# A change to a kernel

A Trainium2 kernel in raw Bass. Each change is traced through the code before it is run; then its result is given, and at the end why.

## The inputs

From the reference program:

~~~python
kernel_name = 'mk_prb_d1_jaxref_r8_b2efb3'
~~~

The reference program's inputs, by name, type and shape:

~~~text
L0_attn_x: float32 [8, 1024, 128]
L0_attn_ln_w: float32 [128]
L0_attn_ln_b: float32 [128]
L0_attn_W_in: float32 [772, 128]
L0_attn_conv_w: float32 [512, 4]
L0_attn_conv_b: float32 [512]
L0_attn_dt_bias: float32 [4]
L0_attn_A_log: float32 [4]
L0_attn_D: float32 [4]
L0_attn_rms_w: float32 [256]
L0_attn_W_out: float32 [128, 256]
L0_ffn_kernel_router_DE: float32 [128, 8]
L0_ffn_kernel_gating_EDF: float32 [8, 128, 256]
L0_ffn_kernel_up_EDF: float32 [8, 128, 256]
L0_ffn_kernel_down_EFD: float32 [8, 256, 128]
~~~

## The kernel

This version passes the check below. Parts that the changes do not touch are left out, as marked.

~~~python
from contextlib import ExitStack
import concourse.bass as bass
from concourse import mybir
F32 = mybir.dt.float32
F32R = mybir.dt.float32r
BF16 = mybir.dt.bfloat16
I32 = mybir.dt.int32
ALU = mybir.AluOpType
ACT = mybir.ActivationFunctionType
AX = mybir.AxisListType.X
P = 128
NB, SEQ, D = 8, 1024, 128
NT = NB * SEQ // P
NH, HD = 4, 64
DI = NH * HD
NS = 128
CONV = DI + 2 * NS
TAPS = 4
PADW = 4
SW = SEQ + PADW
GT = 512
GC = GT // P
NG = NB * SEQ // GT
SC = SEQ // P
NCT = CONV // P
NAT = NCT + DI // P
XT0, BT, CT, ZT0 = 0, 2, 3, 4
ORDER = (BT, CT, XT0, XT0 + 1, ZT0, ZT0 + 1)
HALO = TAPS - 1
E, F = 8, 256
K = 2
ROUTE = E + NH
PS = 2 * P
MP = K * NT * P // PS + E
ROW = D + 4
R = 4
EPS = 1e-5
EXP_FLOOR = -104.0
MASKED = -1.0e30
def program(nc, x, ln_w, ln_b, w_in_t, w_dt, conv_w, conv_b, dt_bias, a_log, d_skip, rms_w, w_out_t,
            router, gate_w, up_w, down_w, out):
    ctx = ExitStack()
    with ctx:
        def sb(name, shape, dt=F32):
            return ctx.enter_context(nc.sbuf_tensor(name, shape, dt))
        def sem(name):
            return ctx.enter_context(nc.semaphore(name))
        bank = [ctx.enter_context(nc.psum_tensor(f"bank{i}", [P, 512], F32)) for i in range(8)]
        slots_d = nc.dram_tensor("slots_d", (MP * PS, ROW), F32, kind="Internal").ap()
        moe_d = nc.dram_tensor("moe_d", (K * NT * P, D), F32, kind="Internal").ap()
        cs_d = nc.dram_tensor("cs_d", (2, NT * NH * P), F32, kind="Internal").ap()
        ncs_d = nc.dram_tensor("ncs_d", (2 * NH, NT, P), F32, kind="Internal").ap()
        x_sb = sb("x_sb", [P, NT, D])
        xw_hi = sb("xw_hi", [P, NB * SW], F32R)
        xw_lo = sb("xw_lo", [P, NB * SW], F32R)
        act = sb("act", [P, 2 * NAT * GT])
        raw = sb("raw", [P, NAT * GT])
# ... lines 58 to 80 left out
        mean, var, r1, q_in, sq2, r12, nm, t_a, t_b, ssq, nmr1 = (tok[:, i, :] for i in range(11))
# ... lines 82 to 91 left out
        xdt = sb("xdt", [P, 2, DI])
# ... lines 93 to 95 left out
        y_sb = sb("y_sb", [P, 2, DI])
        yd_sb = sb("yd_sb", [P, DI])
        yg = sb("yg", [P, 2, DI])
        sq = sb("sq", [P, 2, DI])
        state = sb("state", [P, DI])
        state_k = sb("state_k", [P, DI])
        rows = sb("rows", [P, R, K, ROW])
        slot_st = sb("slot_st", [P, R, K], I32)
        w_raw, wo_raw = act[:, 2048:2816], act[:, 2816:3072].rearrange("p (j d) -> p j d", j=2)
        proj = raw[:, 0:NCT * (HALO + GT)].rearrange("p (i n) -> p i n", i=NCT)
        route_sb = raw[:, 2048:2048 + NT * ROUTE].rearrange("p (t c) -> p t c", c=ROUTE)
        xn2 = [m_sb[:, u, :] for u in range(2)]
        xt_g = [l_sb[:, u, :] for u in range(2)]
# ... lines 109 to 120 left out
        eid_f = raw[:, 1220:1220 + MP]
        tokid = raw[:, 1360:1360 + NT].bitcast(I32)
        rev_i = raw[:, 1424:1432].bitcast(I32)
        ddr0 = raw[:, 1440:1440 + 2 * NH * P // 2]
        ym = [raw[:, r * 2 * D:(r + 1) * 2 * D] for r in range(R)]
        ht = [raw[:, (2 * R + u * 4) * P:(2 * R + u * 4 + 4) * P] for u in range(2)]
        gu_sb = act[:, 0:E * 2 * F]
        dn_sb = act[:, E * 2 * F:E * 2 * F + 2 * E * D]
        ld_w, ld_moe_w, st_zero, st_cs, st_out = (sem(n) for n in ("ld_w", "ld_moe_w", "st_zero", "st_cs", "st_out"))
        scatters = sem("scatters")
        ld_x = [sem(f"ld_x{i}") for i in range(8)]
        ld_dd = [sem(f"ld_dd{i}") for i in range(2)]
        scat = [sem(f"scat{i}") for i in range(R)]
        ld_slot = [sem(f"ld_slot{i}") for i in range(R)]
        st_moe = [sem(f"st_moe{i}") for i in range(R)]
        ld_sum = [sem(f"ld_sum{i}") for i in range(2)]
        st_sum = [sem(f"st_sum{i}") for i in range(2)]
        pool_chain, consts, w_hi_done, wdt_done, lnb_done, dtb_ps, wdve_done = (sem(n) for n in (
            "pool_chain", "consts", "w_hi_done", "wdt_done", "lnb_done", "dtb_ps", "wdve_done"))
        dve_chain, act_chain = sem("dve_chain"), sem("act_chain")
        var_done, sq_r1, q_done, sq_q, norm_done = (sem(n) for n in ("var_done", "sq_r1", "q_done", "sq_q", "norm_done"))
        a_xn, a_tp, a_xt, a_xw, a_hi, a_lo, a_rt, a_rs = (sem(n) for n in (
            "a_xn", "a_tp", "a_xt", "a_xw", "a_hi", "a_lo", "a_rt", "a_rs"))
# ... lines 144 to 148 left out
        proj_ps, proj_done, halo_done, tap0_done, taps_done, silu_done, gate_silu = (sem(n) for n in (
            "proj_ps", "proj_done", "halo_done", "tap0_done", "taps_done", "silu_done", "gate_silu"))
        (dd_done, l_done, front_done, b_done, m_done, xdt_done, xde_done, mid_done, yo_done, y_done, keep_done,
         state_done, yt_done, skip_done, gate_done, sq_done, o_done, o_kept, row_done, xn_done) = (sem(n) for n in (
            "dd_done", "l_done", "front_done", "b_done", "m_done", "xdt_done", "xde_done", "mid_done", "yo_done",
            "y_done", "keep_done", "state_done", "yt_done", "skip_done", "gate_done", "sq_done", "o_done", "o_kept",
            "row_done", "xn_done"))
        (xt_done, xts_done, gu_done, silu_m, h_done, ht_done, hts_done, id_done, out_done, ym_done) = (
            sem(n) for n in ("xt_done", "xts_done", "gu_done", "silu_m", "h_done", "ht_done", "hts_done", "id_done",
                             "out_done", "ym_done"))
        ms_done, rms_sq, rms_done, resid_done, moe_sum, part_done, total_done = (sem(n) for n in (
            "ms_done", "rms_sq", "rms_done", "resid_done", "moe_sum", "part_done", "total_done"))
        def heads_b(t, n):
            return t[:, n, :].unsqueeze(2).broadcast_to([P, NH, HD])
        def by_head(t):
            return t.rearrange("p (h c) -> p h c", h=NH)
        def tile_ix(nn):
            return bass.ds(nn, 1)
        def heads_b2(t, nn):
            return t[:, tile_ix(nn), :].rearrange("p a h -> p (a h)").unsqueeze(2).broadcast_to([P, NH, HD])
        def store_sum(sp, k):
            sp.wait_ge(total_done, k + 1)
            o = (k % 2) * 3072
            sp.dma_start(out[:, 8 * k:8 * k + 8, :].rearrange("p t d -> p (t d)"), act[:, o:o + 1024])\
                .then_inc(st_sum[k % 2], 16)
        block = ctx.enter_context(nc.Block())
        def over_sequences(eng, body):
            body(0)
            with eng.Fori(1, NB - 1) as b:
                body(b)
            body(NB - 1)
        def over_pairs(eng, stages):
            lags = [lag for _, lag in stages]
            lo = 1 + -(-max(lags) // R)
            hi = (MP + min(lags)) // R
            def turn(m, checked):
                for r in range(R):
                    for fn, lag in stages:
                        if not checked or 0 <= m * R + r - lag < MP:
                            fn(m + (r - lag) // R, (r - lag) % R)
            for m in range(lo):
                turn(m, True)
            with eng.Fori(lo, hi) as m:
                turn(m, False)
            for m in range(hi, -(-(MP + max(lags)) // R)):
                turn(m, True)
        def is_first(m):
            return isinstance(m, int) and m <= 0
        def is_last(b):
            return isinstance(b, int) and b == NB - 1
        def group_act(g):
            return act[:, (g % 2) * NAT * GT:(g % 2 + 1) * NAT * GT].rearrange("p (t n) -> p t n", n=GT)
        def in_group(j):
            return slice((j % GC) * P, (j % GC + 1) * P)
        @block.sync
        def _(sp):
            for i in range(8):
                sp.dma_start(x_sb[:, 8 * i:8 * i + 8, :], x[:, 8 * i:8 * i + 8, :]).then_inc(ld_x[i], 16)
            for dst, src in ((cols[:, 0:1], ln_w), (cols[:, 1:2], ln_b), (cols[:, 2:6], conv_b), (cols[:, 6:8], d_skip),
                             (cols[:, 8:10], rms_w), (w_raw, w_in_t), (wdt_sb[:, :], w_dt), (rdt_w[:, 0:E], router),
                             (wo_raw, w_out_t), (dtb_in, dt_bias.broadcast_to([P, NH])),
                             (alog_in, a_log.broadcast_to([P, NH])), (taps[:, :, :], conv_w)):
                sp.dma_start(dst, src).then_inc(ld_w, 16)
            sp.wait_ge(consts, 1)
            for i in range(8):
                n = MP * PS // P // 8
                sp.dma_start(slots_d[i * n * P:(i + 1) * n * P, :].rearrange("(t p) c -> p t c", p=P),
                             rows[:, 0, 0, :].unsqueeze(1).broadcast_to([P, n, ROW])).then_inc(st_zero, 16)
            sp.wait_ge(csp_done, 4)
            for hl in range(2):
                sp.dma_start(cs_d[hl].rearrange("(k p l) -> p k l", p=P, l=P),
                             csp[:, hl, :, :].bitcast(F32)).then_inc(st_cs, 16)
                for k in range(2):
                    nt = NT // 2
                    for h in range(NH):
                        sp.dma_start(ncs_d[hl * NH + h, k * nt:(k + 1) * nt, :],
                                     csp[h:P:NH, 2 + hl, k, :].bitcast(F32)).then_inc(st_cs, 16)
            sp.wait_ge(st_cs, 16 * 2 * (1 + 2 * NH))
            sp.wait_ge(wdve_done, 1)
            def dd_loads(b):
                for i in range(SC // 2):
                    if not (is_first(b) and i < 2):
                        sp.wait_ge(dd_done, b * SC + 2 * i - 2)
                    n = b * SC + 2 * i
                    sp.dma_start(dd_l[0:8, i % 2, :, :].bitcast(F32), ncs_d[:, bass.ds(n, 2), :])\
                        .then_inc(ld_dd[i % 2], 16)
                    sp.dma_start(dd_r[8:10, i % 2, :].bitcast(F32), cs_d[:, bass.ds(n * NH * P, 2 * NH * P)])\
                        .then_inc(ld_dd[i % 2], 16)
            over_sequences(sp, dd_loads)
            sp.wait_ge(gate_done, NT)
            sp.wait_ge(mid_done, NT)
            sp.dma_start(gu_sb.rearrange("p (e g f) -> p e g f", e=E, g=2)[:, :, 0, :],
                         gate_w.rearrange("e d f -> d e f")).then_inc(ld_moe_w, 16)
            sp.dma_start(gu_sb.rearrange("p (e g f) -> p e g f", e=E, g=2)[:, :, 1, :],
                         up_w.rearrange("e d f -> d e f")).then_inc(ld_moe_w, 16)
            sp.dma_start(dn_sb.rearrange("p (j d) -> p j d", d=D),
                         down_w.rearrange("e (j p) d -> p (e j) d", p=P)).then_inc(ld_moe_w, 16)
            for r in range(R):
                sp.wait_ge(scat[r], 16 * K * NT // R)
            def slot_load(m, r):
                if not is_first(m):
                    sp.wait_ge(id_done, (m - 1) * R + r + 1)
                sp.dma_start(rows[:, r, :, :], slots_d[bass.ds((m * R + r) * PS, PS), :]
                             .rearrange("(p c) v -> p c v", c=2)).then_inc(ld_slot[r], 16)
            over_pairs(sp, [(slot_load, 0)])
            for r in range(R):
                sp.wait_ge(st_moe[r], 16 * 2 * MP // R)
            for k in range(8):
                if k >= 2:
                    sp.wait_ge(st_sum[k % 2], 16 * (k // 2))
                    sp.wait_ge(total_done, k - 1)
                o = (k % 2) * 3072
                sp.dma_start(act[:, o:o + 1024], x[:, 8 * k:8 * k + 8, :].rearrange("p t d -> p (t d)"))\
                    .then_inc(ld_sum[k % 2], 16)
                for c in range(K):
                    sp.dma_start(act[:, o + 1024 * (c + 1):o + 1024 * (c + 2)].rearrange("p (t d) -> p t d", d=D),
                                 moe_d[(c * NT + 8 * k) * P:(c * NT + 8 * k + 8) * P, :]
                                 .rearrange("(t p) d -> p t d", p=P)).then_inc(ld_sum[k % 2], 16)
                if k >= 1:
                    store_sum(sp, k - 1)
            store_sum(sp, 7)
            for u in range(2):
                sp.wait_ge(st_sum[u], 16 * 4)
        @block.gpsimd
        def _(pool):
            n = [0]
            def chain(ins):
                n[0] += 1
                ins.then_inc(pool_chain, 1)
                pool.wait_ge(pool_chain, n[0])
# ... lines 279 to 303 left out
            pool.wait_ge(norm_done, 2)
            pool.wait_ge(st_zero, 16 * 8)
            pool.wait_ge(slots_done, 1)
            def inputs_to_end(nn, u):
                pool.wait_ge(xdt_done, nn + 1)
                nc.gpsimd.tensor_tensor(by_head(xde[:, u, :]), by_head(xdt[:, u, :]), heads_b2(e_end, nn),
                                        ALU.mult).then_inc(xde_done, 1)
            def prepare_rows(b, j):
# ... lines 312 to 315 left out
                nc.gpsimd.tensor_copy(rows[:, r, :, D:D + 2],
                                      meta[:, tile_ix(nn), :, :].rearrange("p a k v -> p (a k) v")).then_inc(row_done, 1)
                nc.gpsimd.tensor_copy(slot_st[:, r, :],
                                      slot_i[:, tile_ix(nn), :].rearrange("p a k -> p (a k)")).then_inc(row_done, 1)
                pool.wait_ge(xn_done, nn + 1)
                pool.sem_inc(scatters, 1)
                nc.gpsimd.tensor_copy(rows[:, r, 1, 0:D], rows[:, r, 0, 0:D]).then_inc(row_done, 1)
                pool.wait_ge(row_done, 3 * (nn + 1))
                pool.sem_inc(scatters, 1)
            def scatter(r, c):
                nc.gpsimd.indirect_dma_start(
                    out=slots_d, out_offset=bass.IndirectOffsetOnAxis(ap=slot_st[:, r, c:c + 1], axis=0),
                    in_=rows[:, r, c, :], in_offset=None).then_inc(scat[r], 16)
# ... lines 329 to 342 left out
            def moe_scatter(m, r):
                pool.wait_ge(id_done, m * R + r + 1)
                pool.wait_ge(ym_done, m * R + r + 1)
                pool.sem_inc(scatters, 1)
                for c in range(2):
                    nc.gpsimd.indirect_dma_start(
                        out=moe_d, out_offset=bass.IndirectOffsetOnAxis(ap=slot_st[:, r, c:c + 1], axis=0),
                        in_=ym[r][:, c * D:(c + 1) * D], in_offset=None,
                        bounds_check=K * NT * P - 1, oob_is_err=False).then_inc(st_moe[r], 16)
            over_pairs(pool, [(moe_scatter, 0)])
            for k in range(8):
                o = (k % 2) * 3072
                pool.wait_ge(ld_sum[k % 2], 48 * (k // 2 + 1))
                nc.gpsimd.tensor_tensor(act[:, o + 1024:o + 2048], act[:, o + 1024:o + 2048],
                                        act[:, o + 2048:o + 3072], ALU.add).then_inc(moe_sum, 1)
        @block.scalar
        def _(act_e):
            A = nc.scalar.activation
            n = [0]
            def chain(ins):
                n[0] += 1
                ins.then_inc(act_chain, 1)
                act_e.wait_ge(act_chain, n[0])
# ... lines 366 to 368 left out
            A(sq2, q_in, ACT.Sqrt).then_inc(sq_q, 1)
            act_e.wait_ge(ld_w, 16 * 12)
            A(a_pos, alog_in, ACT.Exp).then_inc(a_exp, 1)
            A(w_hi[:, :], w_raw, ACT.Copy).then_inc(w_hi_done, 1)
            for i in range(2):
                A(wo_sb[:, i, :], wo_raw[:, i, :], ACT.Copy, scale=rms_c[:, i:i + 1]).then_inc(w_hi_done, 1)
            def group(it):
                for u in range(2):
                    g = it * 2 + u
                    act_e.wait_ge(a_tp, g + 1)
                    if not is_first(it):
                        act_e.wait_ge(a_rt, g - 1)
                        act_e.wait_ge(a_lo, g - 1)
                    A(xt_g[u], bank[u][:, :], ACT.Copy).then_inc(a_xt, 1)
                    A(xwf[u], bank[u][:, :], ACT.Identity, bias=lnb_c, scale=lnw_c).then_inc(a_xw, 1)
                    act_e.wait_ge(sq_q, 1)
                    act_e.wait_ge(a_xw, g + 1)
                    A(xw_hi[:, bass.ds(it * SW + PADW + u * GT, GT)], xwf[u], ACT.Copy).then_inc(a_hi, 1)
            group(0)
            with act_e.Fori(1, NB) as it:
                group(it)
            act_e.wait_ge(dabs, 1)
            A(th[2], th[1], ACT.Exp, scale=-1.0).then_inc(dexp, 1)
            act_e.wait_ge(cs_copied, 2)
            A(e_cs[:, :, :], cs_sb[:, :, :], ACT.Exp).then_inc(e_done, 1)
# ... lines 394 to 402 left out
            act_e.wait_ge(norm_done, 2)
            act_e.wait_ge(st_zero, 16 * 8)
            act_e.wait_ge(slots_done, 1)
            act_e.wait_ge(eid_done, 1)
            def keep_proj(g6, i, par):
                act_e.wait_ge(proj_ps, g6 + i + 1)
                t = ORDER[i]
                A(proj[:, t, HALO:] if t < NCT else group_act(par)[:, t, :], bank[0][:, :], ACT.Copy)\
                    .then_inc(proj_done, 1)
            def tap0(g6, i, par):
                act_e.wait_ge(proj_done, g6 + i + 1)
                t = ORDER[i]
                A(group_act(par)[:, t, :], proj[:, t, HALO:], ACT.Identity, bias=cb_c[:, t:t + 1],
                  scale=taps[:, t, HALO:]).then_inc(tap0_done, 1)
            def halo(g, par):
                src = proj[:, :, GT:] if par else xw_hi[:, 0:HALO].bitcast(F32).unsqueeze(1).broadcast_to([P, NCT, HALO])
                A(proj[:, :, 0:HALO], src, ACT.Copy).then_inc(halo_done, 1)
                act_e.wait_ge(halo_done, g + 1)
            def silu(g, par):
                act_e.wait_ge(taps_done, (g + 1) * NCT * HALO)
                act_e.wait_ge(proj_done, (g + 1) * NAT)
                conv, gate = (act[:, (par * NAT + t) * GT:(par * NAT + t + n) * GT]
                              for t, n in ((0, NCT), (NCT, NAT - NCT)))
                A(conv, conv, ACT.Silu).then_inc(silu_done, 1)
                A(gate, gate, ACT.Silu).then_inc(gate_silu, 1)
            def decays(nn, u):
                act_e.wait_ge(dd_done, nn + 1)
                A(l_sb[:, u, :], bank[2][:, :], ACT.Exp).then_inc(l_done, 1)
# ... lines 431 to 437 left out
            def row(nn, r, uses):
                act_e.wait_ge(norm_done, 2)
                if uses is not None:
                    act_e.wait_ge(scat[r], 16 * K * uses)
                t = tile_ix(nn)
                A(rows[:, r, 0, 0:D], x_sb[:, t, :].rearrange("p a d -> p (a d)"), ACT.Identity,
                  bias=nmr1[:, t], scale=r1[:, t]).then_inc(xn_done, 1)
            def keep_out(nn):
                act_e.wait_ge(norm_done, 2)
                act_e.wait_ge(o_done, nn + 1)
                act_e.wait_ge(xn_done, nn + 1)
                A(x_sb[:, tile_ix(nn), :].rearrange("p a d -> p (a d)"), bank[7][:, 0:D], ACT.Copy)
                A(ssq[:, tile_ix(nn)], bank[7][:, D:D + 1], ACT.Copy).then_inc(o_kept, 1)
            def square(nn, u):
                act_e.wait_ge(gate_done, nn + 1)
                A(sq[:, u, :], yg[:, u, :], ACT.Square).then_inc(sq_done, 1)
            def sequence(b):
# ... lines 455 to 474 left out
                        tap0(g6, 2, 1 - g)
                    row(nn, j % R, None if first and j < R else b * 2 + j // R)
                    if more and q < 3:
                        keep_proj(g6, 2 * q + 1, 1 - g)
                    if more and q < 2:
                        tap0(g6, 2 * q + 1, 1 - g)
            over_sequences(act_e, sequence)
            keep_out(NT - 4)
            keep_out(NT - 3)
            for n_ in (NT - 2, NT - 1):
                square(n_, n_ % 2)
            for n_ in (NT - 2, NT - 1):
                keep_out(n_)
            act_e.wait_ge(ms_done, 1)
            A(t_b, t_a, ACT.Sqrt).then_inc(rms_sq, 1)
            def silu_pair(m, r):
                act_e.wait_ge(gu_done, m * R + r + 1)
                for c in range(2):
                    a = A(l_sb[:, r % 2, c * F:(c + 1) * F], bank[2 + 2 * (r % 2) + c][:, 0:F], ACT.Silu)
                a.then_inc(silu_m, 1)
            def hidden_keep(m, r):
                act_e.wait_ge(ht_done, m * R + r + 1)
                A(ht[r % 2], bank[6 + r % 2][:, :], ACT.Copy).then_inc(hts_done, 1)
            over_pairs(act_e, [(silu_pair, 1), (hidden_keep, 2)])
            act_e.wait_ge(rms_done, 1)
            for k in range(8):
                act_e.wait_ge(ld_sum[k % 2], 48 * (k // 2 + 1))
                for i in range(8):
                    t, o = 8 * k + i, (k % 2) * 3072 + i * D
                    A(act[:, o:o + D], act[:, o:o + D], ACT.Identity, bias=nmr1[:, t:t + 1],
                      scale=r12[:, t:t + 1]).then_inc(resid_done, 1)
        @block.tensor
        def _(pe):
            mm = nc.tensor.matmul
            pe.wait_ge(lnb_done, 1)
            mm(bank[7][:, 0:NH], lnb_b[:, :], wdt_sb[:, :], start=True, stop=True).then_inc(dtb_ps, 1)
            pe.wait_ge(wdt_done, 1)
            pe.wait_ge(consts, 2)
# ... lines 513 to 534 left out
            mm(bank[7][:, 0:256], upper[:, :], adt, start=True, stop=True)
            mm(bank[7][:, 256:512], ones[:, :], adt, start=True, stop=True).then_inc(cs_ps, 1)
            pe.wait_ge(cs_copied, 2)
            csf = cs_sb[:, :, :].rearrange("p t h -> p (t h)")
# ... lines 539 to 542 left out
            mm(bank[4][:, :], strict_b[:, :], ohf, start=True, stop=True)
            mm(bank[5][:, :], ones_b[:, :], ohf, start=True, stop=True).then_inc(rank_ps, 1)
            pe.wait_ge(wdve_done, 1)
            pe.wait_ge(w_hi_done, 3)
            for done in (a_hi, a_xt, a_xw, a_rs):
                pe.wait_ge(done, NG)
            pe.wait_ge(a_lo, NG)
            def project(b, half, g6, i):
                if not (isinstance(g6, int) and g6 + i < 1):
# ... lines 552 to 558 left out
            def exponents(b, j):
                nn, pr, o = b * SC + j, (j // 2) % 2, j % 2
                pe.wait_ge(ld_dd[pr], 32 * (b * 2 + j // 4 + 1))
                if not (is_first(b) and j < 1):
                    pe.wait_ge(l_done, nn)
                mm(bank[2][:, :], dd_l[:, pr, o, :], dd_r[:, pr, o * NH * P:(o + 1) * NH * P], start=True, stop=False)
                mm(bank[2][:, :], ident_b[:, :], mask_b[:, :].unsqueeze(1).broadcast_to([P, NH, P]),
                   start=False, stop=True).then_inc(dd_done, 1)
            def front(b, j):
                if j % GC == 0:
                    pe.wait_ge(silu_done, b * 2 + j // GC + 1)
                ab, cs, fb = group_act(j // GC), in_group(j), bank[3 + j % 2]
                mm(fb[:, 0:P], ab[:, BT, cs], ab[:, CT, cs], start=True, stop=True)
                for i, t in enumerate((XT0, XT0 + 1, BT)):
                    tp = nc.tensor.transpose(fb[:, (i + 1) * P:(i + 2) * P], ab[:, t, cs], ident[:, :])
                tp.then_inc(front_done, 1)
            def middle(b, j):
# ... lines 576 to 584 left out
                if j:
                    mm(bank[5][:, DI:2 * DI], group_act(j // GC)[:, CT, in_group(j)], state[:, :], start=True, stop=True)
                mm(bank[6][:, 0:DI], b_sb[:, u, :], xde[:, u, :], start=True, stop=True).then_inc(mid_done, 1)
            def turn_y(nn, u, early):
                pe.wait_ge(y_done, nn + 1)
                if not early:
                    pe.wait_ge(skip_done, nn)
                for c in range(2):
                    tp = nc.tensor.transpose(bank[1][:, c * P:(c + 1) * P], y_sb[:, u, c * P:(c + 1) * P], ident[:, :])
                tp.then_inc(yt_done, 1)
            def project_out(nn, u, early):
                pe.wait_ge(sq_done, nn + 1)
                if not early:
                    pe.wait_ge(o_kept, nn)
                for c in range(2):
                    mm(bank[7][:, 0:D], yg[:, u, c * P:(c + 1) * P], wo_sb[:, c, :], start=(c == 0), stop=(c == 1))
                for c in range(2):
                    m = mm(bank[7][:, D:D + 1], sq[:, u, c * P:(c + 1) * P], ones[:, 0:1], start=(c == 0),
                           stop=(c == 1))
                m.then_inc(o_done, 1)
# ... lines 605 to 632 left out
            over_sequences(pe, sequence)
            project_out(NT - 3, (NT - 3) % 2, False)
            turn_y(NT - 1, (NT - 1) % 2, False)
            project_out(NT - 2, (NT - 2) % 2, False)
            project_out(NT - 1, (NT - 1) % 2, False)
            pe.wait_ge(o_kept, NT)
            pe.wait_ge(ld_moe_w, 48)
            def expert(m, r):
                return pe.value_load(eid[0:1, bass.ds(m * R + r, 1)], min_val=0, max_val=E - 1)
            def gate_up(m, r):
                ex = expert(m, r)
                pe.wait_ge(xts_done, m * R + r + 1)
                for c in range(2):
                    gu = mm(bank[2 + 2 * (r % 2) + c][:, :], xdt[:, r % 2, c * P:(c + 1) * P],
                            gu_sb[:, bass.ds(ex * (2 * F), 2 * F)], start=True, stop=True)
                gu.then_inc(gu_done, 1)
            def turn_x(m, r):
                pe.wait_ge(ld_slot[r], 16 * (m + 1))
                for c in range(2):
                    tp = nc.tensor.transpose(bank[0][:, c * P:(c + 1) * P], rows[:, r, c, 0:D], ident[:, :])
                tp.then_inc(xt_done, 1)
            def turn_h(m, r):
                pe.wait_ge(h_done, m * R + r + 1)
                for i in range(4):
                    tp = nc.tensor.transpose(bank[6 + r % 2][:, i * P:(i + 1) * P], m_sb[:, r % 2, i * P:(i + 1) * P],
                                             ident[:, :])
                tp.then_inc(ht_done, 1)
            def down(m, r):
                ex = expert(m, r)
                pe.wait_ge(hts_done, m * R + r + 1)
                if not (is_first(m) and r < 1):
                    pe.wait_ge(ym_done, m * R + r)
                for c in range(2):
                    for f in range(2):
                        o = mm(bank[1][:, c * D:(c + 1) * D], ht[r % 2][:, (2 * c + f) * P:(2 * c + f + 1) * P],
                               dn_sb[:, bass.ds(ex * (2 * D) + f * D, D)], start=(f == 0), stop=(f == 1))
                o.then_inc(out_done, 1)
            over_pairs(pe, [(gate_up, 1), (turn_x, 0), (turn_h, 2), (down, 3)])
        @block.vector
        def _(dve):
            V = nc.vector
            n = [0]
            def chain(ins):
                n[0] += 1
                ins.then_inc(dve_chain, 1)
                dve.wait_ge(dve_chain, n[0])
# ... lines 679 to 693 left out
            chain(V.tensor_scalar(var, var, 1.0 / D, None, ALU.mult))
            V.tensor_scalar(t_a, var, EPS, None, ALU.add).then_inc(var_done, 1)
            dve.wait_ge(sq_r1, 1)
            chain(V.reciprocal(r1, t_b))
# ... lines 698 to 701 left out
            chain(V.reciprocal(r12, sq2))
            V.tensor_tensor(nmr1, nm, r1, ALU.mult).then_inc(norm_done, 1)
            V.tensor_tensor(r12, r12, r1, ALU.mult).then_inc(norm_done, 1)
            dve.wait_ge(norm_done, 2)
            dve.wait_ge(ld_w, 16 * 12)
            chain(V.memset(lnb_b[:, :], 1.0))
            V.tensor_scalar(lnb_b[:, :], lnb_b[:, :], lnb_c, None, ALU.mult).then_inc(lnb_done, 1)
# ... lines 709 to 716 left out
            for i in range(2):
                for a in range(2):
                    last = V.tensor_copy(dd_r[0:8, i, a * NH * P:(a + 1) * NH * P], ddr0[0:8, :])
            last.then_inc(wdve_done, 1)
            V.tensor_copy(rev, rev_i)
            V.tensor_copy(iota_f, iota_r)
# ... lines 723 to 750 left out
            def over_tok(c):
                return c.unsqueeze(1).broadcast_to([P, NT, NH])
# ... lines 753 to 785 left out
            def over_e(c):
                return c.unsqueeze(2).broadcast_to([P, NT, E])
            def over_t(c):
                return c.unsqueeze(1).broadcast_to([P, NT, E])
# ... lines 790 to 848 left out
            def other_taps(g, par, lo, hi):
                for n_ in range(lo, hi):
# ... lines 851 to 856 left out
                    V.scalar_tensor_tensor(out=group_act(par)[:, t, :], in0=proj[:, t, k:k + GT],
                                           scalar=taps[:, t, k:k + 1], in1=group_act(par)[:, t, :],
                                           op0=ALU.mult, op1=ALU.add).then_inc(taps_done, 1)
            def by_token(b, j, fill):
                nn, u = b * SC + j, j % 2
                fb = bank[3 + u]
                dve.wait_ge(front_done, nn + 1)
                V.tensor_tensor(by_head(xdt[:, u, :]), by_head(fb[:, P:P + DI]), heads_b2(dts, nn),
                                ALU.mult).then_inc(xdt_done, 1)
                V.tensor_copy(b_sb[:, u, :], fb[:, 3 * P:4 * P]).then_inc(b_done, 1)
                fill()
                dve.wait_ge(l_done, nn + 1)
                V.tensor_tensor(m_sb[:, u, :].rearrange("p (h l) -> p h l", h=NH),
                                l_sb[:, u, :].rearrange("p (h l) -> p h l", h=NH),
                                fb[:, 0:P].unsqueeze(1).broadcast_to([P, NH, P]), ALU.mult).then_inc(m_done, 1)
            def outputs(b, j):
                nn, u, later = b * SC + j, j % 2, b * (SC - 1) + j
                dve.wait_ge(mid_done, nn + 1)
                if j:
                    if not (is_first(b) and j == 1):
                        dve.wait_ge(y_done, nn)
                    V.tensor_tensor(by_head(yo_sb[:, :]), by_head(bank[5][:, DI:2 * DI]), heads_b2(e_cs, nn),
                                    ALU.mult).then_inc(yo_done, 1)
                    dve.wait_ge(keep_done, later)
                    V.tensor_tensor(state[:, :], state_k[:, :], bank[6][:, 0:DI], ALU.add).then_inc(state_done, 1)
                    dve.wait_ge(yo_done, later)
                    V.tensor_tensor(y_sb[:, u, :], yo_sb[:, :], bank[5][:, 0:DI], ALU.add).then_inc(y_done, 1)
                else:
                    V.tensor_copy(state[:, :], bank[6][:, 0:DI]).then_inc(state_done, 1)
                    V.tensor_copy(y_sb[:, u, :], bank[5][:, 0:DI]).then_inc(y_done, 1)
            def skip(nn, j):
                ab, cs = group_act(j // GC), in_group(j)
                dve.wait_ge(yt_done, nn + 1)
                if not (isinstance(nn, int) and nn < 1):
                    dve.wait_ge(gate_done, nn)
                for c in range(2):
                    sk = V.scalar_tensor_tensor(out=yd_sb[:, c * P:(c + 1) * P], in0=ab[:, XT0 + c, cs],
                                                scalar=ds_c[:, c:c + 1], in1=bank[1][:, c * P:(c + 1) * P],
                                                op0=ALU.mult, op1=ALU.add)
                sk.then_inc(skip_done, 1)
            def gate(nn, j, group):
                ab, cs, u = group_act(j // GC), in_group(j), j % 2
                dve.wait_ge(skip_done, nn + 1)
                if j % GC == 0:
                    dve.wait_ge(gate_silu, group + 1)
                V.tensor_tensor(yg[:, u, :].rearrange("p (c l) -> p c l", c=2),
                                yd_sb[:, :].rearrange("p (c l) -> p c l", c=2), ab[:, ZT0:ZT0 + 2, cs],
                                ALU.mult).then_inc(gate_done, 1)
            FILL = (((0, 0), (0, 0), (0, 1), (1, 3)),
                    ((3, 4), (4, 5), (5, 6), (6, 7)),
# ... lines 907 to 914 left out
                    def fill(place):
                        if not (last and g == 1):
                            other_taps(b * 2 + g + 1, 1 - g, *FILL[q][place])
# ... lines 918 to 924 left out
                    if not (first and j < 2):
                        gate(nn - 2, (j - 2) % SC, b * 2 + (j - 2) // GC)
                    fill(1)
                    if not (last and j == SC - 1):
                        by_token(b, j + 1, lambda: fill(2))
                    fill(3)
            over_sequences(dve, sequence)
            outputs(NB - 1, SC - 1)
            for n_ in (NT - 2, NT - 1):
                skip(n_, n_ % SC)
                gate(n_, n_ % SC, NG - 1)
            dve.wait_ge(o_kept, NT)
            V.tensor_scalar(t_a, ssq, 1.0 / DI, EPS, ALU.mult, ALU.add).then_inc(ms_done, 1)
            dve.wait_ge(rms_sq, 1)
            chain(V.reciprocal(var, t_b))
            V.tensor_scalar(r12, r1, 1.0, None, ALU.add).then_inc(rms_done, 1)
            for r in range(R):
                dve.wait_ge(scat[r], 16 * K * NT // R)
            def x_keep(m, r):
                dve.wait_ge(xt_done, m * R + r + 1)
                V.tensor_copy(xdt[:, r % 2, :], bank[0][:, 0:PS]).then_inc(xts_done, 1)
            def destination(m, r):
                if not is_first(m):
                    dve.wait_ge(st_moe[r], 16 * 2 * m)
                V.tensor_copy(slot_st[:, r, :], rows[:, r, :, D]).then_inc(id_done, 1)
            def hidden(m, r):
                dve.wait_ge(silu_m, m * R + r + 1)
                for c in range(2):
                    h = V.scalar_tensor_tensor(out=m_sb[:, r % 2, c * F:(c + 1) * F],
                                               in0=l_sb[:, r % 2, c * F:(c + 1) * F],
                                               scalar=rows[:, r, c, D + 1:D + 2],
                                               in1=bank[2 + 2 * (r % 2) + c][:, F:2 * F], op0=ALU.mult, op1=ALU.mult)
                h.then_inc(h_done, 1)
            def y_keep(m, r):
                dve.wait_ge(out_done, m * R + r + 1)
                V.tensor_copy(ym[r], bank[1][:, 0:2 * D]).then_inc(ym_done, 1)
            over_pairs(dve, [(y_keep, 4), (x_keep, 0), (hidden, 1), (destination, 1)])
            for k in range(8):
                o = (k % 2) * 3072
                for i in range(8):
                    t = 8 * k + i
                    dve.wait_ge(resid_done, t + 1)
                    V.scalar_tensor_tensor(out=act[:, o + i * D:o + (i + 1) * D], in0=x_sb[:, t, :],
                                           scalar=var[:, t:t + 1], in1=act[:, o + i * D:o + (i + 1) * D],
                                           op0=ALU.mult, op1=ALU.add).then_inc(part_done, 1)
                dve.wait_ge(part_done, 8 * (k + 1))
                dve.wait_ge(moe_sum, k + 1)
                V.tensor_tensor(act[:, o:o + 1024], act[:, o:o + 1024], act[:, o + 1024:o + 2048], ALU.add)\
                    .then_inc(total_done, 1)
def kernel(**inputs):
    import numpy as np
    import concourse.bacc as bacc
    from concourse.bass_utils import run_bass_kernel_spmd
    a = {k.removeprefix("L0_"): np.asarray(v) for k, v in inputs.items()}
    xi = a["attn_x"]
    w_in = a["attn_W_in"]
    arrays = {
        "x": xi.reshape(NT, P, D).transpose(1, 0, 2),
        "ln_w": a["attn_ln_w"].reshape(D, 1),
        "ln_b": a["attn_ln_b"].reshape(D, 1),
        "w_in_t": w_in[:DI + CONV].T,
        "w_dt": w_in[DI + CONV:].T,
        "conv_w": a["attn_conv_w"].reshape(NCT, P, TAPS).transpose(1, 0, 2),
        "conv_b": a["attn_conv_b"].reshape(NCT, P).T,
        "dt_bias": a["attn_dt_bias"].reshape(1, NH),
        "a_log": a["attn_A_log"].reshape(1, NH),
        "d_skip": np.repeat(a["attn_D"], HD).reshape(2, P).T,
        "rms_w": a["attn_rms_w"].reshape(2, P).T,
        "w_out_t": a["attn_W_out"].T.reshape(2, P, D).transpose(1, 0, 2),
        "router": a["ffn_kernel_router_DE"],
        "gate_w": a["ffn_kernel_gating_EDF"],
        "up_w": a["ffn_kernel_up_EDF"],
        "down_w": a["ffn_kernel_down_EFD"],
    }
    nc = bacc.Bacc("TRN2", target_bir_lowering=False, num_devices=1)
    feeds, args = {}, []
    for name, v in arrays.items():
        v = np.ascontiguousarray(v)
        feeds[f"in_{name}"] = v
        args.append(nc.dram_tensor(f"in_{name}", v.shape, mybir.dt.from_np(v.dtype), kind="ExternalInput").ap())
    args.append(nc.dram_tensor("out_0", (P, NT, D), F32, kind="ExternalOutput").ap())
    program(nc, *args)
    r = run_bass_kernel_spmd(nc, [feeds], core_ids=[0])
    got = r.results[0]["out_0"]
    return np.ascontiguousarray(got.transpose(1, 0, 2)).reshape(NB, SEQ, D)
~~~

## The check

Each version is built for the chip and then run in the instruction-level simulator with its race detector on. The run must end, and the outputs must be finite and agree with the reference within bounds. A version can fail by a data race, a semaphore race, a deadlock, NaN or inf, wrong values, a read of memory that it has not written, or a refusal by the build. The simulator fills memory that was never written with NaN and refuses most reads of bytes that still belong to an earlier tile.

## Change 1, to the kernel above

~~~diff
--- before.py
+++ after.py
@@ -34,6 +34,7 @@
 MP = K * NT * P // PS + E
 ROW = D + 4
 R = 4
+TURN0, TURN1 = 2, MP // R
 EPS = 1e-5
 EXP_FLOOR = -104.0
 MASKED = -1.0e30
@@ -99,6 +100,8 @@
         sq = sb("sq", [P, 2, DI])
         state = sb("state", [P, DI])
         state_k = sb("state_k", [P, DI])
+        x_hi = sb("x_hi", [P, 2, PS], F32R)
+        x_lo = sb("x_lo", [P, 2, PS], F32R)
         rows = sb("rows", [P, R, K, ROW])
         slot_st = sb("slot_st", [P, R, K], I32)
         w_raw, wo_raw = act[:, 2048:2816], act[:, 2816:3072].rearrange("p (j d) -> p j d", j=2)
@@ -124,17 +127,21 @@
         ddr0 = raw[:, 1440:1440 + 2 * NH * P // 2]
         ym = [raw[:, r * 2 * D:(r + 1) * 2 * D] for r in range(R)]
         ht = [raw[:, (2 * R + u * 4) * P:(2 * R + u * 4 + 4) * P] for u in range(2)]
-        gu_sb = act[:, 0:E * 2 * F]
-        dn_sb = act[:, E * 2 * F:E * 2 * F + 2 * E * D]
-        ld_w, ld_moe_w, st_zero, st_cs, st_out = (sem(n) for n in ("ld_w", "ld_moe_w", "st_zero", "st_cs", "st_out"))
+        gu_raw = [raw[:, i * 1024:(i + 1) * 1024] for i in range(3)] + [act[:, 0:1024]]
+        gu_hi, gu_lo = xw_hi[:, 0:E * 2 * F], xw_lo[:, 0:E * 2 * F]
+        dn_sb = act[:, 1024:1024 + 2 * E * D]
+        x_again = [act[:, 3072 + r * D:3072 + (r + 1) * D] for r in range(R)]
+        y_ch = [[t[:, o + c * 1024:o + (c + 1) * 1024].rearrange("p (t d) -> p t d", d=D) for c in range(K)]
+                for t, o in ((act, 0), (act, 2048), (act, 4096), (raw, 0))]
+        ld_w, ld_moe_w, ld_moe_w2, st_zero, st_cs, st_out = (sem(n) for n in ("ld_w", "ld_moe_w", "ld_moe_w2", "st_zero", "st_cs", "st_out"))
         scatters = sem("scatters")
         ld_x = [sem(f"ld_x{i}") for i in range(8)]
         ld_dd = [sem(f"ld_dd{i}") for i in range(2)]
         scat = [sem(f"scat{i}") for i in range(R)]
         ld_slot = [sem(f"ld_slot{i}") for i in range(R)]
         st_moe = [sem(f"st_moe{i}") for i in range(R)]
-        ld_sum = [sem(f"ld_sum{i}") for i in range(2)]
-        st_sum = [sem(f"st_sum{i}") for i in range(2)]
+        ld_again = [sem(f"ld_again{i}") for i in range(R)]
+        ld_sum = [sem(f"ld_sum{i}") for i in range(8)]
         pool_chain, consts, w_hi_done, wdt_done, lnb_done, dtb_ps, wdve_done = (sem(n) for n in (
             "pool_chain", "consts", "w_hi_done", "wdt_done", "lnb_done", "dtb_ps", "wdve_done"))
         dve_chain, act_chain = sem("dve_chain"), sem("act_chain")
@@ -156,8 +163,9 @@
         (xt_done, xts_done, gu_done, silu_m, h_done, ht_done, hts_done, id_done, out_done, ym_done) = (
             sem(n) for n in ("xt_done", "xts_done", "gu_done", "silu_m", "h_done", "ht_done", "hts_done", "id_done",
                              "out_done", "ym_done"))
-        ms_done, rms_sq, rms_done, resid_done, moe_sum, part_done, total_done = (sem(n) for n in (
-            "ms_done", "rms_sq", "rms_done", "resid_done", "moe_sum", "part_done", "total_done"))
+        gu_hi_done, gu_lo_done, xhi_done = sem("gu_hi_done"), sem("gu_lo_done"), sem("xhi_done")
+        ms_done, rms_sq, rms_done, resid_done, x_summed, moe_sum, total_done = (sem(n) for n in (
+            "ms_done", "rms_sq", "rms_done", "resid_done", "x_summed", "moe_sum", "total_done"))
         def heads_b(t, n):
             return t[:, n, :].unsqueeze(2).broadcast_to([P, NH, HD])
         def by_head(t):
@@ -166,31 +174,28 @@
             return bass.ds(nn, 1)
         def heads_b2(t, nn):
             return t[:, tile_ix(nn), :].rearrange("p a h -> p (a h)").unsqueeze(2).broadcast_to([P, NH, HD])
-        def store_sum(sp, k):
-            sp.wait_ge(total_done, k + 1)
-            o = (k % 2) * 3072
-            sp.dma_start(out[:, 8 * k:8 * k + 8, :].rearrange("p t d -> p (t d)"), act[:, o:o + 1024])\
-                .then_inc(st_sum[k % 2], 16)
         block = ctx.enter_context(nc.Block())
         def over_sequences(eng, body):
             body(0)
             with eng.Fori(1, NB - 1) as b:
                 body(b)
             body(NB - 1)
-        def over_pairs(eng, stages):
-            lags = [lag for _, lag in stages]
-            lo = 1 + -(-max(lags) // R)
-            hi = (MP + min(lags)) // R
+        def over_pairs(eng, stages, beside=()):
             def turn(m, checked):
                 for r in range(R):
                     for fn, lag in stages:
                         if not checked or 0 <= m * R + r - lag < MP:
                             fn(m + (r - lag) // R, (r - lag) % R)
-            for m in range(lo):
+                    if not checked:
+                        for fn in beside:
+                            fn(m - TURN0, r)
+            lags = [lag for _, lag in stages]
+            assert (TURN1 - TURN0) * R == NT and 0 <= min(lags) and max(lags) <= R
+            for m in range(TURN0):
                 turn(m, True)
-            with eng.Fori(lo, hi) as m:
+            with eng.Fori(TURN0, TURN1) as m:
                 turn(m, False)
-            for m in range(hi, -(-(MP + max(lags)) // R)):
+            for m in range(TURN1, -(-(MP + max(lags)) // R)):
                 turn(m, True)
         def is_first(m):
             return isinstance(m, int) and m <= 0
@@ -235,14 +240,17 @@
                     sp.dma_start(dd_r[8:10, i % 2, :].bitcast(F32), cs_d[:, bass.ds(n * NH * P, 2 * NH * P)])\
                         .then_inc(ld_dd[i % 2], 16)
             over_sequences(sp, dd_loads)
+            def gate_up_load(dst, e, n, signal):
+                for g, w in enumerate((gate_w, up_w)):
+                    sp.dma_start(dst.rearrange("p (e g f) -> p e g f", e=n, g=2)[:, :, g, :],
+                                 w[e:e + n].rearrange("e d f -> d e f")).then_inc(signal, 16)
+            sp.wait_ge(taps_done, NG * NCT * HALO)
+            gate_up_load(raw[:, 0:3072], 0, 6, ld_moe_w)
+            sp.wait_ge(gate_done, NT - GC)
+            gate_up_load(act[:, 0:1024], 6, 2, ld_moe_w2)
+            sp.dma_start(dn_sb.rearrange("p (j d) -> p j d", d=D),
+                         down_w.rearrange("e (j p) d -> p (e j) d", p=P)).then_inc(ld_moe_w2, 16)
             sp.wait_ge(gate_done, NT)
-            sp.wait_ge(mid_done, NT)
-            sp.dma_start(gu_sb.rearrange("p (e g f) -> p e g f", e=E, g=2)[:, :, 0, :],
-                         gate_w.rearrange("e d f -> d e f")).then_inc(ld_moe_w, 16)
-            sp.dma_start(gu_sb.rearrange("p (e g f) -> p e g f", e=E, g=2)[:, :, 1, :],
-                         up_w.rearrange("e d f -> d e f")).then_inc(ld_moe_w, 16)
-            sp.dma_start(dn_sb.rearrange("p (j d) -> p j d", d=D),
-                         down_w.rearrange("e (j p) d -> p (e j) d", p=P)).then_inc(ld_moe_w, 16)
             for r in range(R):
                 sp.wait_ge(scat[r], 16 * K * NT // R)
             def slot_load(m, r):
@@ -250,25 +258,26 @@
                     sp.wait_ge(id_done, (m - 1) * R + r + 1)
                 sp.dma_start(rows[:, r, :, :], slots_d[bass.ds((m * R + r) * PS, PS), :]
                              .rearrange("(p c) v -> p c v", c=2)).then_inc(ld_slot[r], 16)
-            over_pairs(sp, [(slot_load, 0)])
+            def load_next(m, r):
+                sp.wait_ge(x_summed, m * R + r + 1)
+                sp.dma_start(x_again[r], x[:, bass.ds((m * R + r + R) % NT, 1), :].rearrange("p a d -> p (a d)"))\
+                    .then_inc(ld_again[r], 16)
+            for r in range(R):
+                sp.dma_start(x_again[r], x[:, r, :]).then_inc(ld_again[r], 16)
+            over_pairs(sp, [(slot_load, 0)], [load_next])
             for r in range(R):
                 sp.wait_ge(st_moe[r], 16 * 2 * MP // R)
             for k in range(8):
-                if k >= 2:
-                    sp.wait_ge(st_sum[k % 2], 16 * (k // 2))
-                    sp.wait_ge(total_done, k - 1)
-                o = (k % 2) * 3072
-                sp.dma_start(act[:, o:o + 1024], x[:, 8 * k:8 * k + 8, :].rearrange("p t d -> p (t d)"))\
-                    .then_inc(ld_sum[k % 2], 16)
+                if k >= 4:
+                    sp.wait_ge(total_done, k - 3)
                 for c in range(K):
-                    sp.dma_start(act[:, o + 1024 * (c + 1):o + 1024 * (c + 2)].rearrange("p (t d) -> p t d", d=D),
+                    sp.dma_start(y_ch[k % 4][c],
                                  moe_d[(c * NT + 8 * k) * P:(c * NT + 8 * k + 8) * P, :]
-                                 .rearrange("(t p) d -> p t d", p=P)).then_inc(ld_sum[k % 2], 16)
-                if k >= 1:
-                    store_sum(sp, k - 1)
-            store_sum(sp, 7)
-            for u in range(2):
-                sp.wait_ge(st_sum[u], 16 * 4)
+                                 .rearrange("(t p) d -> p t d", p=P)).then_inc(ld_sum[k], 16)
+            for k in range(8):
+                sp.wait_ge(total_done, k + 1)
+                sp.dma_start(out[:, 8 * k:8 * k + 8, :], x_sb[:, 8 * k:8 * k + 8, :]).then_inc(st_out, 16)
+            sp.wait_ge(st_out, 16 * 8)
         @block.gpsimd
         def _(pool):
             n = [0]
@@ -351,10 +360,8 @@
                         bounds_check=K * NT * P - 1, oob_is_err=False).then_inc(st_moe[r], 16)
             over_pairs(pool, [(moe_scatter, 0)])
             for k in range(8):
-                o = (k % 2) * 3072
-                pool.wait_ge(ld_sum[k % 2], 48 * (k // 2 + 1))
-                nc.gpsimd.tensor_tensor(act[:, o + 1024:o + 2048], act[:, o + 1024:o + 2048],
-                                        act[:, o + 2048:o + 3072], ALU.add).then_inc(moe_sum, 1)
+                pool.wait_ge(ld_sum[k], 32)
+                nc.gpsimd.tensor_tensor(y_ch[k % 4][0], y_ch[k % 4][0], y_ch[k % 4][1], ALU.add).then_inc(moe_sum, 1)
         @block.scalar
         def _(act_e):
             A = nc.scalar.activation
@@ -478,7 +485,16 @@
                         keep_proj(g6, 2 * q + 1, 1 - g)
                     if more and q < 2:
                         tap0(g6, 2 * q + 1, 1 - g)
+                    if last and g == 1 and q:
+                        weights_high(q - 1)
+            def weights_high(i):
+                if i < 3:
+                    act_e.wait_ge(ld_moe_w, 32)
+                else:
+                    act_e.wait_ge(ld_moe_w2, 48)
+                A(gu_hi[:, i * 1024:(i + 1) * 1024], gu_raw[i], ACT.Copy).then_inc(gu_hi_done, 1)
             over_sequences(act_e, sequence)
+            weights_high(3)
             keep_out(NT - 4)
             keep_out(NT - 3)
             for n_ in (NT - 2, NT - 1):
@@ -495,14 +511,17 @@
             def hidden_keep(m, r):
                 act_e.wait_ge(ht_done, m * R + r + 1)
                 A(ht[r % 2], bank[6 + r % 2][:, :], ACT.Copy).then_inc(hts_done, 1)
-            over_pairs(act_e, [(silu_pair, 1), (hidden_keep, 2)])
-            act_e.wait_ge(rms_done, 1)
-            for k in range(8):
-                act_e.wait_ge(ld_sum[k % 2], 48 * (k // 2 + 1))
-                for i in range(8):
-                    t, o = 8 * k + i, (k % 2) * 3072 + i * D
-                    A(act[:, o:o + D], act[:, o:o + D], ACT.Identity, bias=nmr1[:, t:t + 1],
-                      scale=r12[:, t:t + 1]).then_inc(resid_done, 1)
+            def y_keep(m, r):
+                if isinstance(m, int) and m * R + r == MP - 1:
+                    act_e.wait_ge(id_done, MP)
+                act_e.wait_ge(out_done, m * R + r + 1)
+                A(ym[r], bank[1][:, 0:2 * D], ACT.Copy).then_inc(ym_done, 1)
+            def residual(m, r):
+                act_e.wait_ge(rms_done, 1)
+                act_e.wait_ge(ld_again[r], 16 * (m + 1))
+                t = tile_ix(m * R + r)
+                A(x_again[r], x_again[r], ACT.Identity, bias=nmr1[:, t], scale=r12[:, t]).then_inc(resid_done, 1)
+            over_pairs(act_e, [(y_keep, 4), (silu_pair, 1), (hidden_keep, 2)], [residual])
         @block.tensor
         def _(pe):
             mm = nc.tensor.matmul
@@ -636,15 +655,16 @@
             project_out(NT - 2, (NT - 2) % 2, False)
             project_out(NT - 1, (NT - 1) % 2, False)
             pe.wait_ge(o_kept, NT)
-            pe.wait_ge(ld_moe_w, 48)
+            pe.wait_ge(gu_lo_done, 1)
             def expert(m, r):
                 return pe.value_load(eid[0:1, bass.ds(m * R + r, 1)], min_val=0, max_val=E - 1)
             def gate_up(m, r):
                 ex = expert(m, r)
                 pe.wait_ge(xts_done, m * R + r + 1)
                 for c in range(2):
-                    gu = mm(bank[2 + 2 * (r % 2) + c][:, :], xdt[:, r % 2, c * P:(c + 1) * P],
-                            gu_sb[:, bass.ds(ex * (2 * F), 2 * F)], start=True, stop=True)
+                    for a, (xs, w) in enumerate(((x_hi, gu_hi), (x_hi, gu_lo), (x_lo, gu_hi))):
+                        gu = mm(bank[2 + 2 * (r % 2) + c][:, :], xs[:, r % 2, c * P:(c + 1) * P],
+                                w[:, bass.ds(ex * (2 * F), 2 * F)], start=(a == 0), stop=(a == 2))
                 gu.then_inc(gu_done, 1)
             def turn_x(m, r):
                 pe.wait_ge(ld_slot[r], 16 * (m + 1))
@@ -928,11 +948,20 @@
                     if not (last and j == SC - 1):
                         by_token(b, j + 1, lambda: fill(2))
                     fill(3)
+                    if last and g == 1 and q:
+                        weights_low(q - 1)
+            def weights_low(i):
+                dve.wait_ge(gu_hi_done, i + 1)
+                c = slice(i * 1024, (i + 1) * 1024)
+                w = V.tensor_tensor(gu_lo[:, c], gu_raw[i], gu_hi[:, c].bitcast(F32), ALU.subtract)
+                if i == 3:
+                    w.then_inc(gu_lo_done, 1)
             over_sequences(dve, sequence)
             outputs(NB - 1, SC - 1)
             for n_ in (NT - 2, NT - 1):
                 skip(n_, n_ % SC)
                 gate(n_, n_ % SC, NG - 1)
+            weights_low(3)
             dve.wait_ge(o_kept, NT)
             V.tensor_scalar(t_a, ssq, 1.0 / DI, EPS, ALU.mult, ALU.add).then_inc(ms_done, 1)
             dve.wait_ge(rms_sq, 1)
@@ -942,7 +971,10 @@
                 dve.wait_ge(scat[r], 16 * K * NT // R)
             def x_keep(m, r):
                 dve.wait_ge(xt_done, m * R + r + 1)
-                V.tensor_copy(xdt[:, r % 2, :], bank[0][:, 0:PS]).then_inc(xts_done, 1)
+                V.tensor_copy(x_hi[:, r % 2, :], bank[0][:, 0:PS]).then_inc(xhi_done, 1)
+                dve.wait_ge(xhi_done, m * R + r + 1)
+                V.tensor_tensor(x_lo[:, r % 2, :], bank[0][:, 0:PS], x_hi[:, r % 2, :].bitcast(F32), ALU.subtract)\
+                    .then_inc(xts_done, 1)
             def destination(m, r):
                 if not is_first(m):
                     dve.wait_ge(st_moe[r], 16 * 2 * m)
@@ -955,22 +987,18 @@
                                                scalar=rows[:, r, c, D + 1:D + 2],
                                                in1=bank[2 + 2 * (r % 2) + c][:, F:2 * F], op0=ALU.mult, op1=ALU.mult)
                 h.then_inc(h_done, 1)
-            def y_keep(m, r):
-                dve.wait_ge(out_done, m * R + r + 1)
-                V.tensor_copy(ym[r], bank[1][:, 0:2 * D]).then_inc(ym_done, 1)
-            over_pairs(dve, [(y_keep, 4), (x_keep, 0), (hidden, 1), (destination, 1)])
+            def residual(m, r):
+                dve.wait_ge(resid_done, m * R + r + 1)
+                t = tile_ix(m * R + r)
+                xt = x_sb[:, t, :].rearrange("p a d -> p (a d)")
+                V.scalar_tensor_tensor(out=xt, in0=xt, scalar=var[:, t], in1=x_again[r], op0=ALU.mult, op1=ALU.add)\
+                    .then_inc(x_summed, 1)
+            over_pairs(dve, [(x_keep, 0), (destination, 2), (hidden, 1)], [residual])
             for k in range(8):
-                o = (k % 2) * 3072
-                for i in range(8):
-                    t = 8 * k + i
-                    dve.wait_ge(resid_done, t + 1)
-                    V.scalar_tensor_tensor(out=act[:, o + i * D:o + (i + 1) * D], in0=x_sb[:, t, :],
-                                           scalar=var[:, t:t + 1], in1=act[:, o + i * D:o + (i + 1) * D],
-                                           op0=ALU.mult, op1=ALU.add).then_inc(part_done, 1)
-                dve.wait_ge(part_done, 8 * (k + 1))
+                dve.wait_ge(x_summed, NT)
                 dve.wait_ge(moe_sum, k + 1)
-                V.tensor_tensor(act[:, o:o + 1024], act[:, o:o + 1024], act[:, o + 1024:o + 2048], ALU.add)\
-                    .then_inc(total_done, 1)
+                V.tensor_tensor(x_sb[:, 8 * k:8 * k + 8, :], x_sb[:, 8 * k:8 * k + 8, :],
+                                y_ch[k % 4][0], ALU.add).then_inc(total_done, 1)
 def kernel(**inputs):
     import numpy as np
     import concourse.bacc as bacc
~~~

### Trace

1. The diff, hunk by hunk.
- `TURN0, TURN1 = 2, MP // R`. New SBUF `x_hi`, `x_lo` (F32R, [P,2,256]).
- New views: `gu_raw` (raw 0:3072, act 0:1024), `gu_hi`/`gu_lo` (xw_hi/xw_lo 0:4096), `dn_sb` (act 1024:3072), `x_again` (act 3072:3584), `y_ch` (act 0:6144 and raw 0:2048).
- Semaphores: `ld_moe_w2`, `ld_again[4]`, `ld_sum[8]`, `gu_hi_done`, `gu_lo_done`, `xhi_done`, `x_summed`; `st_sum`, `part_done` go.
- `store_sum` goes; `over_pairs` gains `beside`.
- SP: weight loads earlier, `load_next`, new final loads and stores from x_sb.
- Pool: add on `y_ch`.
- ACT: `weights_high`, `y_keep` taken over, `residual` beside the pairs.
- PE: `gu_lo_done` wait, three matmuls per c.
- DVE: `weights_low`, split `x_keep`, `destination` at lag 2, `residual`, final add into x_sb.

2. Constants. MP = 2*64*128/256 + 8 = 72, so TURN1 = 18 and (18-2)*4 = 64 = NT; the assert holds with max lag 4. The old bounds were lo = 2 and hi = 18, the same. raw has 3072 columns, act 6144, xw_hi 8*1028 = 8224; every view fits. The new tensors take 4 KiB per partition; left-out allocations prevent a total.

3. Does the early load of raw hit a live reader? SP waits `taps_done` at 16*4*3 = 192, the last tap of group 15. Those taps read proj after ACT's halo and tap0; gate tiles t >= 4 go to act, not raw. Group, sequence, project and other_taps are partly left out, but no printed line reads raw after that. Six experts fill 6*512 = 3072 columns; two DMAs give 32, which `weights_high(0..2)` await.

4. The act half. `gate_done >= 60` means tokens 0..59, so groups through 14, have finished: gate follows skip, skip follows yt, yt follows y, y follows mid. Half 0 (0:3072) is free. The three DMAs on `ld_moe_w2` give 48, the awaited value. Half 1 is touched by `x_again` only after `gate_done` 64. The dropped `mid_done` wait is implied.

5. `gu_hi` overwrites xw_hi, which PE reads in project. The printed `keep_proj` waits `proj_ps`, and for group 15 it runs during g = 0 (2q+1 = 5 at q = 2). ACT has then seen the reads finish. The par-0 halo read of columns 0:3 precedes too. DVE writes `gu_lo` only after `gu_hi_done`. At q = 1 DVE waits on ACT at q = 1; the visible ACT tail (`square(NT-2)`, `keep_out(NT-4)`) suggests ACT lags on gates already issued, so no printed line closes a cycle.

6. Arithmetic in gate_up: `(x_hi, gu_hi), (x_hi, gu_lo), (x_lo, gu_hi)`, start at a = 0 and stop at a = 2, on separate banks for c = 0 and 1, 512 columns each. Operands are all F32R written by ACT or DVE. `x_lo` reads one PSUM input and one SBUF input, legal by the Trainium skill's PSUM page. The `xhi_done` wait orders the same-engine read after write.

7. Buffer reuse for pair n. `x_keep(n)` rewrites x_hi[n%2] after DVE's `hidden(n-2)`, which waits `silu_m`, which waits `gu_done`. PE's turn_x(n+1) follows gate_up(n), which waits `xts_done` n+1, placed on the second bank[0] read. Both close.

8. `y_keep` now runs on ACT. Does anything still order its write of ym[r] after the old scatter? `destination(n)` waits `st_moe[r]` at 32*m, on DVE step n+2, before `hidden(n+1)`. ACT at step n+3 ran `hidden_keep(n+1)`, which depends on `hidden(n+1)`; `y_keep(n)` is step n+4. For n = 71 no hidden(72) exists, and `act_e.wait_ge(id_done, MP)` covers it. Closed.

9. rows reuse: `slot_load(n)` waits `id_done` n-3, that is destination(n-4), which on DVE follows hidden(n-4) by a step. Fine.

10. Deadlock among the beside stages. At step s, t = s-8. SP issues slot_load(s), then waits `x_summed` t+1. DVE reaches residual(t) after hidden(s-1), which needs ACT's silu(s-1) and PE's gate_up(s-1). None of these needs slot_load(s+1). `destination(n)` at step n+2 needs y_keep(n-4) at ACT step n, needing down(n-4) at PE step n-1. No cycle.

11. `x_again` counts. The prologue gives each r 16. In the loop, `load_next(m, r)` waits `x_summed` m*4+r+1 and issues x tile (m*4+r+4) % 64. m = 0, r = 0: tile 4, second increment, awaited by residual(1,0) at 32. m = 7: tile 32, awaited at 144. m = 15, r = 0: tile 64 % 64 = 0, so a wrapped load nobody uses is issued into act 3072:3200. In all each r gets 17 DMAs, 272; the largest wait, at residual m = 15, is 16*16 = 256.

12. What writes those bytes next? After the pairs, SP waits only `st_moe[r]`, then for k = 1 issues `sp.dma_start(y_ch[k % 4][c], ...)`. y_ch[1][1] is act 3072:4096, covering all four x_again tiles 3072:3584. Does any wait cover the seventeenth DMAs? `x_summed` 64 covers the reads of the sixteenth loads only; `st_moe` comes from Pool's scatters; `ld_again` appears in no other wait. The DMA page of the Trainium skill states that DMAs through one queue start in order but complete their writes without order, and that the completion semaphore is the ordering. So two DMA writes within act 3072:3584 are unordered. In time the wrapped load would normally land long before, but nothing proves it.

13. The rest of the tail. y_ch[0] and y_ch[1] cover dn_sb, read by down; st_moe follows ym, which follows out_done. y_ch[3] covers ym and ht, likewise finished. For k >= 4, `total_done` k-3 frees the slot after Pool's and DVE's reads. `ld_sum[k]` gets 32 and is awaited at 32. The final add waits `x_summed` 64 and `moe_sum`; stores follow `total_done`, and `st_out` ends at 128 unless left-out lines use it.

14. Weighing. The single fault met is the write-write race of step 12, present on every schedule as a missing order, with finite and probably correct values. The `%` on a loop register inside `bass.ds` is a minor doubt about the build. The forecast is a data race report on act 3072:3584, between the wrapped `load_next` and the `y_ch[1][1]` load.

Verdict before the run: it fails with a data race (chance of passing: 24 in 100).

### Result

The version failed with a data race.

~~~text
RaceCondition: Single-core race (core 0)
WRITE(act) without proper synchronization with prior op WRITE(act) that updates ld_again3 to 272, but this WRITE only waited on ld_again3 >= 256. Both are SDMA packets (numbered per (queue, engine) ring, over the whole run, in the order their producers registered them): prior is packets on HWDGE queue of SP (qSPDynamicHW) engines 0,1,2,3,4,5,6,7,8,9,10,11,12,13,14,15 (#253 on engine 0); current is packets on HWDGE queue of SP (qSPDynamicHW) engines 0,1,2,3,4,5,6,7,8,9,10,11,12,13,14,15 (#257 on engine 0): same ring (engine 0), but no packet from #253 up to (not including) #257 carries DMB or W [cut]
Prior Instruction I-327 :  SP DMACopy out=[dt.float32@act_set+3456:[[6144, 128], [1, 128]], R64[SP_bcreg0_lo:SP_bcreg0_hi]] in=[dt.float32@in_x_set:R[SP_tmp_325][[8192, 128], [1, 128]], R64[SP_bcreg0_lo:SP_bcreg0_hi]] queue=qSPDynamicHW mode=Copy oob_is_err=True cce_op=AluOpType.bypass single_packet=False ant_dge_precooked=True  update:S[ld_again3]+=16
Current Instruction I-337 :  SP DMACopy out=[dt.float32@act_set+3072:[[6144, 128], [128, 8], [1, 128]]] in=[dt.float32@moe_d_set+1179648:[[128, 128], [16384, 8], [1, 128]]] queue=qSPDynamicHW mode=Copy oob_is_err=True cce_op=AluOpType.bypass single_packet=False ant_dge_precooked=True  update:S[ld_sum1]+=16
~~~

## Trying a fix

Steps 11 and 12 already found this: ld_again3 reaching 272 is the seventeenth, wrapped load into act 3456:3584, while residual awaited only 256. I-337, signalling ld_sum1, is the load of y_ch[1][1] at act 3072:4096. SP must await all four final counts first.

~~~diff
--- before.py
+++ after.py
@@ -268,4 +268,5 @@
             for r in range(R):
                 sp.wait_ge(st_moe[r], 16 * 2 * MP // R)
+                sp.wait_ge(ld_again[r], 16 * (NT // R + 1))
             for k in range(8):
                 if k >= 4:
~~~

Each ld_again counter gets one prologue load and sixteen loop loads, so 16 * (64 // 4 + 1) = 272 is reachable and covers every write to x_again before the final loads. All those DMAs are issued earlier on SP and depend on nothing later, so no deadlock arises. No space or increment is added. The remaining risk is a second fault that the first report hid, likely in the early weight loads or left-out lines. Chance of passing: 84 in 100.

The patched version passed the check.

The run confirms that awaiting 272 on each `ld_again[r]` closes the reported race and that the rest passes; the patched version was not run on a chip. It cures the fault. The four wrapped loads are still issued and used by nothing. The wait also holds back the `k = 0` load, which touches none of their bytes.

## Why change 1 failed

The rule that decides the case is the DMA page's of the Trainium skill: a write after an earlier write is not ordered, not even through one queue, and the completion semaphore at its full count is the order. A load that nobody uses is still a write, and it has to be known complete before another DMA writes the same bytes.

Before the change no load was surplus. Each load into act in the final part raised `ld_sum[k % 2]`, Pool and ACT waited for `48 * (k // 2 + 1)`, and a slot was loaded again only after `st_sum` and `total_done`.

On a chip a late write of x could replace a row of the `moe_d` data: possible by that page's rule, unlikely in time because the `st_moe` waits lie between; not run.

The trace in hindsight. Steps 11 and 12 decided it, and both hold for the load that the report names, `ld_again3`'s; step 12's "`ld_again` appears in no other wait" is a statement about the printed lines.

One sentence of step 2 is false: the old `lo` was not 2 for every engine. For SP's `slot_load` and Pool's `moe_scatter`, whose only lag is 0, `1 + -(-max(lags) // R)` gave 1; the slip does not touch the verdict.

Steps 3 and 5 rested partly on left-out lines, step 5 on a guess about ACT's lag; step 2 could form no space total. The failing run settles that the build accepted the `%` index and the space. The patched version keeps the early weight loads, `weights_high`, `weights_low` and the moved `y_keep` as they were, so its pass shows that the check finds no fault in them either.

To carry over. In a prefetch loop that loads one round ahead, count loads against waits per buffer: a wrapped last load that nobody awaits still writes, and sharing a DMA queue with the buffer's next load does not order the two writes.
